# A change to a kernel

A Trainium2 kernel in raw Bass. Each change is traced through the code before it is run; then its result is given, and at the end why.

## The kernel

This version passes the check below. Parts that the changes do not touch are left out, as marked.

~~~python
from contextlib import ExitStack
import numpy as np
import concourse.bass as bass
from concourse import mybir
F32 = mybir.dt.float32
F32R = mybir.dt.float32r
BF16 = mybir.dt.bfloat16
I32 = mybir.dt.int32
I16 = mybir.dt.int16
ALU = mybir.AluOpType
ACT = mybir.ActivationFunctionType
AX = mybir.AxisListType
RMAX = bass.bass_isa.ReduceOp.max
P = 128
EPS = 1e-5
MASKED = -(2.0 ** 73)
ROUND = 1.5 * 2.0 ** 23
def wait(eng, sem, value):
    if not isinstance(value, int) or value > 0:
        eng.wait_ge(sem, value)
# ... lines 21 to 24 left out
def pipelined(eng, n, step):
# ... lines 26 to 28 left out
    if n > 4:
        with eng.Fori(1, (n - 2) // 2) as i:
# ... lines 31 to 34 left out
def pipelined_deep(eng, n, step):
    step(None, None, 0, 1, 1)
    step(None, 0, 1, 2, 0)
    step(0, 1, 2, 3, 1)
    if n > 4:
        with eng.Fori(1, n // 2 - 1) as i:
            step(2 * i - 1, 2 * i, 2 * i + 1, 2 * i + 2, 0)
            step(2 * i, 2 * i + 1, 2 * i + 2, 2 * i + 3, 1)
# ... lines 43 to 48 stand in the diff
            k = 6 * i + m - lag
            if not ends or 0 <= k < n:
                f(k, 2 * i + (m - lag) // 3, (m - lag) % 6)
    for m in range(6):
        at(0, m, True)
    if n > 12:
        with eng.Fori(1, n // 6 - 1) as i:
            for m in range(6):
                at(i, m, False)
    for m in range(6 + max(lag for lag, _ in stages)):
        at(n // 6 - 1, m, True)
class Core:
# ... lines 61 to 68 left out
    def sb(self, name, shape, dt):
        return self.stack.enter_context(self.nc.sbuf_tensor(name, shape, dt))
    def sem(self, name):
        if self.sems is not None:
            self.sems.append(self.nc.alloc_semaphore(name=name))
            return self.sems[-1]
        return self.stack.enter_context(self.nc.semaphore(name))
def load_and_prepare(nc, dram, T, bank):
    NB = T["batches"]
    with ExitStack() as stack:
        core = Core(nc, stack)
# ... lines 80 to 102 left out
        def _(act):
            act.wait_ge(w_in, 16 * len(weights))
            nc.scalar.copy(T["wv"][0][:, :], wv[:, :]).then_inc(wv_hi, 1)
            nc.scalar.copy(T["gate_up"][0][:, :, :, :], gu[:, :, :, :]).then_inc(gu_hi, 1)
            for k in range(4):
                act.wait_ge(qk_done, k + 1)
                nc.scalar.copy(T["m"][:, 4 * k:4 * k + 4, :], bank[k][:, :].rearrange("p (h c) -> p h c", h=4)).then_inc(qk_kept, 1)
            act.wait_ge(prepared, 1)
        @block.tensor
        def _(pe):
            pe.wait_ge(w_in, 16 * len(weights))
            for h in range(16):
                mm = pe.matmul(bank[h // 4][:, (h % 4) * P:(h % 4 + 1) * P], wq[:, h, :], wk[:, h, :], start=True, stop=True)
                if h % 4 == 3:
                    mm.then_inc(qk_done, 1)
        @block.vector
        def _(dve):
# ... lines 120 to 127 left out
            nc.vector.tensor_copy(T["identb"][:, :], T["ident"][:, :])
            nc.vector.tensor_copy(T["onerow"][:, :, :], T["ident"][:, 0:16].unsqueeze(2).to_broadcast([P, 16, P]))
            nc.vector.tensor_copy(T["onerow_f"][:, :], T["ident"][:, 0:1].to_broadcast([P, P]))
# ... lines 131 to 133 left out
            nc.vector.tensor_tensor(T["gate_up"][1][:, :, :, :], gu[:, :, :, :], T["gate_up"][0][:, :, :, :].bitcast(F32),
                                    ALU.subtract).then_inc(prepared, 1)
            statistics(3)
def row_scales(nc, name, jobs):
    with ExitStack() as stack:
        core = Core(nc, stack)
# ... lines 140 to 143 left out
        first = core.sb(name + "_first", [P, n], F32)
        step = core.sem(name + "_vector_step")
# ... lines 146 to 149 left out
        def _(dve):
# ... lines 151 to 156 left out
            for stats, mean, rstd, p, twice in jobs:
# ... lines 158 to 162 left out
                then(nc.vector.tensor_tensor(v, stats[0:p, :, 2], stats[0:p, :, 5], ALU.add))
                then(nc.vector.tensor_scalar(gap, gap, 0.25, EPS, ALU.mult, ALU.add))
                then(nc.vector.scalar_tensor_tensor(v, v, 1.0 / P, gap, ALU.mult, ALU.add))
                nc.vector.tensor_scalar(v, v, 0.0, None, ALU.add).then_inc(var_ready, 1)
                roots += 1
                dve.wait_ge(rooted, roots)
                if not twice:
                    then(nc.vector.reciprocal(rstd[0:p, :, 0], r))
                    continue
                then(nc.vector.reciprocal(f, r))
                then(nc.vector.tensor_scalar(v, v, -EPS, None, ALU.add))
                then(nc.vector.tensor_tensor(v, v, f, ALU.mult))
                then(nc.vector.tensor_tensor(v, v, f, ALU.mult))
                nc.vector.tensor_scalar(v, v, EPS, None, ALU.add).then_inc(var_ready, 1)
                roots += 1
                dve.wait_ge(rooted, roots)
                then(nc.vector.reciprocal(r, r))
                then(nc.vector.tensor_tensor(rstd[0:p, :, 0], r, f, ALU.mult))
        @block.scalar
        def _(act):
            roots = 0
            for stats, mean, rstd, p, twice in jobs:
                for _ in range(1 + twice):
                    roots += 1
                    act.wait_ge(var_ready, roots)
                    nc.scalar.activation(root[0:p, :], var[0:p, :], ACT.Sqrt).then_inc(rooted, 1)
# ... lines 189 to 484 stand in the diff
    with ExitStack() as stack:
        core = Core(nc, stack)
        xT_all = core.sb("f0_xT_all", [P, NG, 512], F32)
        above = core.sb("f0_weight", [P, NB, 16], F32)
        share = core.sb("f0_share", [P, NB, 1], F32)
        with ExitStack() as s:
            route_all(nc, Core(nc, s), T, bank, xT_all, above, share)
        rows_r = core.sb("f0_expert_rows_r", [48, 4, P], F32R)
# ... lines 493 to 500 left out
        zeroed = core.sem("f0_zeroed")
# ... lines 502 to 514 left out
        y_done = core.sem("f0_y_done")
        x_ready = core.sem("f0_x_ready")
        COMB, GATE, UP, SPREAD, Y = bank[0], bank[2:4], bank[4:6], (bank[1], bank[6]), bank[7]
        block = stack.enter_context(nc.Block())
        @block.gpsimd
        def _(pool):
            nc.gpsimd.memset(combine[:, :, :, :], 0.0).then_inc(zeroed, 1)
        @block.vector
        def _(dve):
            dve.wait_ge(zeroed, 1)
            def add(b):
                dve.wait_ge(y_done, b + 1)
                for k in range(4):
                    nc.vector.tensor_tensor(T["x"][:, 4 * b + k, :], Y[:, k * P:(k + 1) * P], T["x"][:, 4 * b + k, :], ALU.add).then_inc(x_ready, 1)
            def statistics(b):
                dve.wait_ge(x_ready, 4 * b + 4)
                for k in range(4):
                    nc.vector.bn_stats(T["x_stats"][:, 4 * b + k, :], T["x"][:, 4 * b + k, :])
            def weigh(b, j, p):
                dve.wait_ge(hidden_done, 6 * b + j + 1)
                dve.wait_ge(spread_done, 4 * b + j - 1)
                nc.vector.tensor_tensor(hidden[:, p, j, :], SPREAD[j % 2][:, :], hidden[:, p, j, :], ALU.mult).then_inc(weighed_done, 1)
            def hide(b, j, p):
# ... lines 538 to 544 left out
                if j == 0:
                    wait(dve, y_done, b - 1)
                nc.vector.tensor_tensor(hidden[:, p, j, :], UP[j % 2][:, :], silu[:, j % 2, :], ALU.mult).then_inc(hidden_done, 1)
            def step(late, b, n, t, p):
# ... lines 549 to 551 left out
                if n is not None:
                    wait(dve, comb_turned, n)
                    nc.vector.tensor_tensor(combine[:, :, 0:3, :], above[:, bass.ds(4 * n, 4), :].unsqueeze(2).to_broadcast([P, 4, 3, 16]),
                                            share[:, bass.ds(4 * n, 4), :].unsqueeze(3).to_broadcast([P, 4, 3, 16]), ALU.mult).then_inc(comb_ready, 1)
# ... lines 556 to 609 left out
        def _(pe):
# ... lines 611 to 625 left out
            def down(b, k, p):
# ... lines 627 to 630 left out
                for j in range(6):
                    mm = pe.matmul(Y[:, k * P:(k + 1) * P], hidden[:, p, j, k * P:(k + 1) * P], T["down"][:, j, :],
# ... lines 633 to 635 left out
            def step(late, b, n, t, p):
                for j in range(6):
# ... lines 638 to 641 left out
                    if n is not None and j == 1:
                        pe.wait_ge(comb_ready, n + 1)
                        wait(pe, comb_lo_ready, n)
                        for k in range(4):
                            mm = pe.transpose(COMB[:, k * P:(k + 1) * P], combine[:, k, :, :].rearrange("p r e -> p (r e)"), T["ident"][:, :])
                        mm.then_inc(comb_turned, 1)
            pipelined_deep(pe, NG, step)
def route_all(nc, core, T, bank, xT_all, above, share):
    NB = T["batches"]
    NG = NB // 4
    BIG = 1e30
    xn = core.sb("fr_xn", [P, 2, 4, P], F32)
# ... lines 654 to 665 left out
    xn_ready = core.sem("fr_xn_ready")
    turned = core.sem("fr_turned")
# ... lines 668 to 672 left out
    TURN, LOGITS = bank[0:2], bank[2:4]
    with nc.Block() as block:
# ... lines 675 to 690 left out
        def _(pe):
            def step(b, n, p):
                q = 1 - p
                if n is not None:
                    pe.wait_ge(xn_ready, 2 * n + 2)
                    wait(pe, xT_kept, n - 1)
                    for k in range(4):
                        mm = pe.transpose(TURN[q][:, k * P:(k + 1) * P], xn[:, q, k, :], T["ident"][:, :])
                    mm.then_inc(turned, 1)
                if b is not None:
                    pe.wait_ge(xT_ready, b + 1)
                    wait(pe, score_ready, b - 1)
                    for k in range(4):
                        mm = pe.matmul(LOGITS[p][:, 16 * k:16 * k + 16], xT[:, p, k * P:(k + 1) * P], T["router"][:, :], start=True, stop=True)
# ... lines 705 to 708 left out
            def step(b, n, p):
                if n is None:
                    return
                wait(pool, turned, n - 1)
                rows, wide = bass.ds(4 * n, 4), [P, 4, P]
                nc.gpsimd.tensor_tensor(xn[:, 1 - p, :, :], T["x"][:, rows, :], T["mean"][:, rows, :].to_broadcast(wide), ALU.subtract).then_inc(xn_ready, 1)
                pool.wait_ge(xn_ready, 2 * n + 1)
                nc.gpsimd.tensor_tensor(xn[:, 1 - p, :, :], xn[:, 1 - p, :, :], T["rstd"][:, rows, :].to_broadcast(wide), ALU.mult).then_inc(xn_ready, 1)
            pipelined(pool, NG, step)
        @block.vector
        def _(dve):
# ... lines 720 to 727 left out
            def route(H, score, biased, left, top8, over, tie, above, share, hi2, lo2, best, second, third):
# ... lines 729 to 760 left out
                kept = rank[:, :].unsqueeze(2).to_broadcast([P, 4 * H, 4])
# ... lines 762 to 793 left out
            for part in range(4):
                H = NB // 4
# ... lines 796 to 799 left out
def attention1(nc, dram, T, bank):
    NB = T["batches"]
    S = 77
    BLOCKS = ((0, P), (P, S))
    J = P + S
    SCALE = 64 ** -0.5
    with ExitStack() as stack:
        core = Core(nc, stack)
        ctx = core.sb("a1_ctx", [S, 2, P], F32)
        xn = core.sb("a1_xn", [P, P], F32)
# ... lines 810 to 815 left out
        v1 = core.sb("a1_v_and_one", [P, 2, 2, 16, 65], F32)
        negmax = core.sb("a1_negmax", [P, 16], F32)
        shift = core.sb("a1_shift", [P, 2, P], BF16)
        probs = core.sb("a1_probs", [P, 2, 2, 512], F32)
        rden = core.sb("a1_rden", [P, 4], F32)
        o = core.sb("a1_o", [P, 16, 64], F32)
        oT = core.sb("a1_oT", [P, 8, P], F32)
        ctx_in = [core.sem(f"a1_ctx_in{k}") for k in range(2)]
        zeroed = core.sem("a1_zeroed")
        cn_ready = core.sem("a1_cn_ready")
        xn_ready = core.sem("a1_xn_ready")
        turned = core.sem("a1_turned")
# ... lines 828 to 835 left out
        rough_done = core.sem("a1_rough_done")
        max_done = core.sem("a1_max_done")
        max_turned = core.sem("a1_max_turned")
        shift_ready = core.sem("a1_shift_ready")
        scores_done = core.sem("a1_scores_done")
        exp_done = core.sem("a1_exp_done")
        av_done = core.sem("a1_av_done")
        rden_done = core.sem("a1_rden_done")
        o_ready = core.sem("a1_o_ready")
        o_turned = core.sem("a1_o_turned")
        oT_ready = core.sem("a1_oT_ready")
        y_done = core.sem("a1_y_done")
        x_ready = core.sem("a1_x_ready")
        parked = core.sem("a1_parked")
        TURN, GB, VB, ROUGH, SCORES, AV = bank[0], bank[1], bank[2], bank[3:5], bank[5:7], bank[7]
# ... lines 851 to 858 left out
            def load(b, k):
                sp.wait_ge(cn_ready, b - 1)
                sp.dma_start(ctx[:, k, :], dram["ctx"][b]).then_inc(ctx_in[k], 16)
# ... lines 862 to 878 left out
            def keep_max(n, k):
                dve.wait_ge(rough_done, 8 * n + k + 1)
                if k == 0:
                    wait(dve, max_turned, n)
                nc.vector.tensor_reduce(negmax[:, 2 * k:2 * k + 2], ROUGH[k % 2][:, :].rearrange("p (h j) -> p h j", h=2)[:, :, 0:J],
                                        AX.X, ALU.max, negate=True).then_inc(max_done, 1)
# ... lines 885 to 893 left out
            def turn_rows(t, p):
                wait(dve, turned, t)
                nc.vector.tensor_scalar(xn[:, :], T["x"][:, t, :], T["mean"][:, t, :], T["rstd"][:, t, :],
                                        ALU.subtract, ALU.mult).then_inc(xn_ready, 1)
                wait(dve, ctx_in[p], t * 8 + 16 - 8 * p)
                nc.vector.tensor_scalar(cn[:, :], ctx[:, p, :], T["ctx_mean"][0:S, t, :], T["ctx_rstd"][0:S, t, :],
                                        ALU.subtract, ALU.mult).then_inc(cn_ready, 1)
# ... lines 901 to 911 left out
            def low_queries(n, c, q):
                dve.wait_ge(g_hi_ready, 4 * n + c + 1)
                nc.vector.tensor_tensor(g_lo[:, q, 512 * c:512 * c + 512], GB[:, :], g_hi[:, q, 512 * c:512 * c + 512].bitcast(F32),
                                        ALU.subtract).then_inc(g_lo_ready, 1)
# ... lines 916 to 952 left out
            def exponential(b, c, k):
                rows = BLOCKS[k][1]
                act.wait_ge(scores_done, 8 * b + 2 * c + k + 1)
                wait(act, av_done, 4 * b + c - 1 if c else 4 * b)
                nc.scalar.activation(probs[0:rows, c % 2, k, :], SCORES[k][0:rows, :], ACT.Exp, scale=SCALE).then_inc(exp_done, 1)
            def turn_o(b, half):
                act.wait_ge(o_turned, 2 * b + half + 1)
                if half == 0:
                    wait(act, y_done, b)
                nc.scalar.copy(oT[:, 4 * half:4 * half + 4, :], VB[:, :].rearrange("p (k t) -> p k t", k=4)).then_inc(oT_ready, 1)
# ... lines 963 to 971 left out
            def high_rows(t, b, p):
                act.wait_ge(kv_ready, 2 * t + 2)
                if b is not None:
                    act.wait_ge(scores_done, 8 * b + 8)
                nc.scalar.copy(kv_hi[:, p, :], kv[:, :]).then_inc(kv_hi_ready, 1)
# ... lines 977 to 1034 left out
            def rough(n, k, q):
                pe.wait_ge(g_hi_ready, 4 * n + k // 2 + 1)
                wait(pe, max_done, 8 * n + max(k - 1, 0))
                for i in range(2):
                    h = 2 * k + i
                    mm = pe.matmul(ROUGH[k % 2][:, 256 * i:256 * i + 256], g_hi[:, q, h * P:(h + 1) * P], kv_hi[:, q, :], start=True, stop=True)
                mm.then_inc(rough_done, 1)
            def weigh(b, c, p):
                pe.wait_ge(exp_done, 8 * b + 2 * c + 2)
                wait(pe, o_ready, 4 * b + c)
                if c == 0:
                    pe.wait_ge(v_kept, 4 * b + 4)
                for i in range(4):
                    for k, (_, rows) in enumerate(BLOCKS):
                        mm = pe.matmul(AV[:, 65 * i:65 * i + 65], probs[0:rows, c % 2, k, i * P:(i + 1) * P],
                                       v1[0:rows, p, k, 4 * c + i, :], start=(k == 0), stop=(k == 1))
                mm.then_inc(av_done, 1)
# ... lines 1052 to 1064 left out
            def turn_rows(t):
                pe.wait_ge(xn_ready, t + 1)
                pe.wait_ge(cn_ready, t + 1)
                wait(pe, x_ready, t - 2)
                pe.transpose(TURN[:, 0:P], xn[:, :], T["ident"][:, :])
                pe.transpose(TURN[:, P:J], cn[:, :], T["ident"][0:S, 0:S]).then_inc(turned, 1)
# ... lines 1071 to 1116 left out
        core = Core(nc, stack)
# ... lines 1118 to 1138 left out
    NB = T["batches"]
    with ExitStack() as stack:
        core = Core(nc, stack)
        raw = [core.sb(f"f1_{n}_raw", [P, 12, 32], F32) for n in ("gate", "up", "down")]
        step = core.sb("f1_weight_step", [P, 3, 12], F32)
        inverse = core.sb("f1_weight_inverse", [P, 3, 12], F32)
        turned = core.sb("f1_weight_turned", [P, 2, 3, P], F32)
        w_in = core.sem("f1_weights_in")
        zeroed = core.sem("zeroed")
        chain = core.sem("f1_weight_step_done")
        turn_done = core.sem("f1_weight_turn_done")
        kept = core.sem("f1_weight_kept")
# ... lines 1151 to 1207 left out
    NB = T["batches"]
    NG = NB // 4
    with ExitStack() as kept:
        core = Core(nc, kept)
        W = T["ffn1"]
# ... lines 1213 to 1237 left out
        core = Core(nc, stack)
        step = core.sem("fp_peak_step")
# ... lines 1240 to 1253 left out
def quantise_x(nc, T, W, bank, codes, peaks, scales):
    NG = codes.shape[1]
    with ExitStack() as stack:
        core = Core(nc, stack)
        xn = core.sb("fq_xn", [P, 2, 4, P], F32)
# ... lines 1259 to 1264 left out
        scaled = core.sem("fq_scaled")
        rounded = core.sem("fq_rounded")
        turned = core.sem("fq_turned")
        kept = core.sem("fq_codes_kept")
# ... lines 1269 to 1273 left out
        TURN, OUT = bank[0:2], bank[2:8]
# ... lines 1275 to 1308 left out
            def step(b, n, p):
                if n is None:
                    return
                wait(pool, scaled, n - 1)
                rows, wide = bass.ds(4 * n, 4), [P, 4, P]
                nc.gpsimd.tensor_tensor(xn[:, 1 - p, :, :], T["x"][:, rows, :], T["mean"][:, rows, :].to_broadcast(wide), ALU.subtract).then_inc(centred, 1)
                pool.wait_ge(centred, n + 1)
                nc.gpsimd.tensor_tensor(xn[:, 1 - p, :, :], xn[:, 1 - p, :, :], T["rstd"][:, rows, :].to_broadcast(wide), ALU.mult).then_inc(normal, 1)
# ... lines 1317 to 1325 left out
            def step(late, b, n, t, p):
                if n is not None:
                    if late is not None:
                        wait(act, product_done, 6 * late + 6)
                    act.wait_ge(xq_ready, n + 1)
                    nc.scalar.copy(hi[:, 1 - p, :], xq[:, 1 - p, :]).then_inc(hi_ready, 1)
                if t is not None:
                    keep(t, p)
# ... lines 1334 to 1360 left out
def gate_and_up(nc, T, W, bank, codes, spare, peaks, scales, gated, up, round_col):
    NG = codes.shape[1]
    with ExitStack() as stack:
        core = Core(nc, stack)
# ... lines 1365 to 1385 left out
        GATE, UP = bank[0:3], bank[3:6]
# ... lines 1387 to 1403 left out
            def scale(k, g, m):
                dve.wait_ge(sig_ready, k + 1)
                nc.vector.tensor_scalar(sig[:, m % 3, :], sig[:, m % 3, :], 65536.0, ROUND, ALU.mult, ALU.add).then_inc(scaled_ready, 1)
# ... lines 1407 to 1469 left out
        core = Core(nc, stack)
# ... lines 1471 to 1476 left out
        o_ready = core.sem("fm_o_ready")
# ... lines 1478 to 1505 left out
        core = Core(nc, stack)
# ... lines 1507 to 1511 left out
        y_done = core.sem("fp_y_done")
# ... lines 1513 to 1515 left out
        Y = bank[0:2]
# ... lines 1517 to 1531 left out
            def add(b, p):
                turn = 8 * (b - p)
                dve.wait_ge(y_done, b + 1)
                wait(dve, stored[p], turn)
                dve.wait_ge(x_in[p], turn + 16)
                nc.vector.tensor_tensor(y[:, p, :, :], Y[p][:, :].rearrange("p (k c) -> p k c", k=4), x[:, p, :, :], ALU.add).then_inc(sum_ready, 1)
            def step(b, n, p):
                if n is not None:
                    quantised(n, 1 - p)
                if b is not None:
                    add(b, p)
# ... lines 1543 to 1559 left out
            def load(g, p):
                sp.dma_start(x[:, p, :, :], rows(dram["x_parked"], g)).then_inc(x_in[p], 16)
# ... lines 1562 to 1576 left out
    NB = dram["x"].shape[0]
    with ExitStack() as top:
        core = Core(nc, top)
        bank = [top.enter_context(nc.psum_tensor(f"bank{k}", [P, 512], F32)) for k in range(8)]
        T = {
            "batches": NB,
            "x": core.sb("x", [P, max(NB, 64), P], F32),
            "ident": core.sb("ident", [P, P], F32),
            "identb": core.sb("identb", [P, P], BF16),
            "x_stats": core.sb("x_stats", [P, NB, 6], F32),
            "ctx_stats": core.sb("ctx_stats", [P, NB, 6], F32),
            "mean": core.sb("x_mean", [P, NB, 1], F32),
            "ctx_mean": core.sb("ctx_mean", [P, NB, 1], F32),
            "rstd": core.sb("x_rstd", [P, NB, 1], F32),
# ... lines 1591 to 1599 left out
                "headmask": core.sb("headmask", [P, 4], F32),
                "groupmask": core.sb("groupmask", [P, 4], F32),
# ... lines 1602 to 1605 left out
                "onerow_f": core.sb("onerow_f", [P, P], F32),
# ... lines 1607 to 1611 left out
                "w_out0": core.sb("w_out0", [P, P], F32),
                "bout_row": core.sb("bout_row", [P, P], F32),
# ... lines 1614 to 1640 left out
def kernel(**inputs):
# ... lines 1642 to 1671 left out
    dram = {k: nc.dram_tensor(f"in_{k}", v.shape, _mybir.dt.from_np(v.dtype), kind="ExternalInput").ap() for k, v in arrays.items()}
# ... lines 1673 to 1677 left out
~~~

## The check

Each version is built for the chip and then run in the instruction-level simulator with its race detector on. The run must end, and the outputs must be finite and agree with the reference within bounds. A version can fail by a data race, a semaphore race, a deadlock, NaN or inf, wrong values, a read of memory that it has not written, or a refusal by the build. The simulator fills memory that was never written with NaN and refuses most reads of bytes that still belong to an earlier tile.

## Change 1, to the kernel above

~~~diff
--- before.py
+++ after.py
@@ -43,6 +43,17 @@
     step(n - 3, n - 2, n - 1, None, 0)
     step(n - 2, n - 1, None, None, 1)
     step(n - 1, None, None, None, 0)
+def pipelined_by_four(eng, n, step):
+    def at(m, k):
+        step(*(i if not isinstance(i, int) or 0 <= i < n else None for i in (m - 2, m - 1, m, m + 1)), k)
+    for m in range(4):
+        at(m, m)
+    if n > 8:
+        with eng.Fori(1, n // 4 - 1) as i:
+            for k in range(4):
+                at(4 * i + k, k)
+    for m in range(n - 4, n + 2):
+        at(m, m % 4)
 def staggered(eng, n, stages):
     def at(i, m, ends):
         for lag, f in stages:
@@ -189,296 +200,287 @@
 def attention0(nc, dram, T, bank):
     NB = T["batches"]
     S = 77
-    SP = 78
+    W = 4 * S
     D = 128
     SCALE = float(1.0 / np.sqrt(np.float32(D)))
     with ExitStack() as stack:
         core = Core(nc, stack, clear=True)
-        ctx = core.sb("a0_ctx", [S, 2, D], F32)
-        mask = core.sb("a0_mask", [P, 2, S], I32)
+        ctx = core.sb("a0_ctx", [S, 4, D], F32)
+        mask = core.sb("a0_mask", [P, 4, S], I32)
         maskb = core.sb("a0_mask_bias", [P, 2, S], BF16)
         xn = core.sb("a0_xn", [P, D], F32)
-        q_hi = core.sb("a0_q_hi", [P, 2, 4, P], F32R)
-        q_lo = core.sb("a0_q_lo", [P, 2, 4, P], F32R)
-        q_f = core.sb("a0_q_f", [P, 4, P], F32)
-        k_hi = core.sb("a0_k_hi", [P, 2, SP], F32R)
-        k_lo = core.sb("a0_k_lo", [P, 2, SP], F32R)
-        k_apart = core.sb("a0_k_apart", [P, 2, 4 * SP], F32R)
-        v1 = core.sb("a0_v_and_one", [S, 2, 16, 9], F32)
-        ones = core.sb("a0_ones", [S, 16, 8], F32)
-        negmax = core.sb("a0_negmax", [P, 16], F32)
-        bias = core.sb("a0_bias", [P, 2, 16, SP], BF16)
-        groups = core.sb("a0_groups", [P, 4, SP], F32)
-        any_key = core.sb("a0_any_key", [P, 1], F32)
-        scale_q = core.sb("a0_query_scale", [P, 1], F32)
-        probs = core.sb("a0_probs", [S, 4, 512], F32)
+        q_hi = core.sb("a0_q_hi", [P, 2, P], F32R)
+        q_lo = core.sb("a0_q_lo", [P, 2, P], F32R)
+        k_hi = core.sb("a0_k_hi", [P, S], F32R)
+        k_lo = core.sb("a0_k_lo", [P, S], F32R)
+        kb_hi = core.sb("a0_k_by_head_hi", [P, 2, W], F32R)
+        kb_lo = core.sb("a0_k_by_head_lo", [P, 2, W], F32R)
+        heads = core.sb("a0_heads", [P, 4, S], F32)
+        v = core.sb("a0_v_by_head", [S, 4, 4, D + 8], F32)
+        ones = core.sb("a0_ones", [S, 4, 4, 8], F32)
+        negmax = core.sb("a0_negmax", [P, 16], BF16)
+        probs = core.sb("a0_probs", [P, 2, 16, S], F32)
+        den = core.sb("a0_den", [P, 16], F32)
         rden = core.sb("a0_rden", [P, 16], F32)
-        o = core.sb("a0_o", [P, D], F32)
+        turnedP = core.sb("a0_turned_probs", [S, 2, 4, 512], F32)
         oT = core.sb("a0_oT", [P, P], F32)
-        ctx_in = [core.sem(f"a0_ctx_in{k}") for k in range(2)]
-        mask_in = [core.sem(f"a0_mask_in{k}") for k in range(2)]
+        ctx_in = [core.sem(f"a0_ctx_in{k}") for k in range(4)]
+        mask_in = [core.sem(f"a0_mask_in{k}") for k in range(4)]
         zeroed = core.sem("a0_zeroed")
         mask_ready = core.sem("a0_mask_ready")
         v_ready = core.sem("a0_v_ready")
         xn_ready = core.sem("a0_xn_ready")
-        qk_turned = core.sem("a0_qk_turned")
-        blocked = core.sem("a0_blocked")
+        turned = core.sem("a0_turned")
         q_hi_ready = core.sem("a0_q_hi_ready")
         k_hi_ready = core.sem("a0_k_hi_ready")
         q_lo_ready = core.sem("a0_q_lo_ready")
         k_lo_ready = core.sem("a0_k_lo_ready")
-        apart_ready = core.sem("a0_k_apart_ready")
-        rough_done = core.sem("a0_rough_done")
+        kb_ready = core.sem("a0_k_by_head_ready")
+        masked = core.sem("a0_masked")
         max_done = core.sem("a0_max_done")
-        scale_step = core.sem("a0_query_scale_step")
-        bias_ready = core.sem("a0_bias_ready")
-        scores_done = core.sem("a0_scores_done")
+        shifted = core.sem("a0_shifted")
         exp_done = core.sem("a0_exp_done")
+        den_done = core.sem("a0_den_done")
+        rden_done = core.sem("a0_rden_done")
+        scaled = core.sem("a0_probs_scaled")
+        probs_turned = core.sem("a0_probs_turned")
+        kept = core.sem("a0_turned_probs_kept")
         av_done = core.sem("a0_av_done")
-        rden_done = core.sem("a0_rden_done")
-        o_ready = core.sem("a0_o_ready")
-        o_turned = core.sem("a0_o_turned")
         oT_ready = core.sem("a0_oT_ready")
         y_done = core.sem("a0_y_done")
         x_ready = core.sem("a0_x_ready")
         ctx_stat_done = core.sem("a0_ctx_stat_done")
-        TURN, ROUGH, AV, SCORES = bank[0], bank[1:3], bank[3], bank[4:8]
-        YT = TURN[:, 256:384]
+        TURN, PT, AV, SCORES = bank[0], bank[1:3], bank[3], bank[4:8]
+        Y = AV[:, 128:256]
         block = stack.enter_context(nc.Block())
         @block.sync
         def _(sp):
             def load(b, k, first):
                 if not first:
-                    wait(sp, v_ready, b - 1)
-                    wait(sp, ctx_stat_done, b - 1)
-                    wait(sp, qk_turned, b - 1)
-                    wait(sp, mask_ready, b - 1)
+                    wait(sp, v_ready, b - 3)
+                    wait(sp, ctx_stat_done, b - 3)
+                    wait(sp, turned, b - 3)
+                    wait(sp, mask_ready, b - 3)
                 sp.dma_start(ctx[:, k, :], dram["ctx"][b]).then_inc(ctx_in[k], 16)
                 sp.dma_start(mask[:, k, :], dram["mask"][b]).then_inc(mask_in[k], 16)
-            load(0, 0, True)
-            load(1, 1, True)
-            with sp.Fori(1, NB // 2) as pair:
-                b = 2 * pair
-                load(b, 0, False)
-                load(b + 1, 1, False)
+            for k in range(4):
+                load(k, k, True)
+            with sp.Fori(1, NB // 4) as i:
+                for k in range(4):
+                    load(4 * i + k, k, False)
         @block.gpsimd
         def _(pool):
-            nc.gpsimd.memset(v1[:, :, :, :], 1.0).then_inc(zeroed, 1)
-            nc.gpsimd.memset(groups[:, :, :], 0.0).then_inc(zeroed, 1)
-            nc.gpsimd.memset(ones[:, :, :], 1.0).then_inc(zeroed, 1)
+            nc.gpsimd.memset(v[:, :, :, :], 0.0).then_inc(zeroed, 1)
+            nc.gpsimd.memset(ones[:, :, :, :], 1.0).then_inc(zeroed, 1)
+            nc.gpsimd.memset(heads[:, :, :], 0.0).then_inc(zeroed, 1)
             pool.wait_ge(zeroed, 3)
-            def biases(n, i, q, b):
-                pool.wait_ge(max_done, 4 * n + i + 1)
-                if b is not None and i == 0:
-                    pool.wait_ge(scores_done, 4 * b)
-                nc.gpsimd.tensor_tensor(bias[:, q, 4 * i:4 * i + 4, 0:S], maskb[:, q, :].unsqueeze(1).to_broadcast([P, 4, S]),
-                                        negmax[:, 4 * i:4 * i + 4].unsqueeze(2).to_broadcast([P, 4, S]), ALU.add).then_inc(bias_ready, 1)
-            def prepare(t, p):
-                pool.wait_ge(ctx_in[p], t * 8 + 16 - 8 * p)
-                wait(pool, av_done, 4 * (t - 1))
-                nc.gpsimd.tensor_tensor(v1[:, p, :, 0:8], ctx[:, p, :].rearrange("s (h d) -> s h d", h=16),
-                                        ones[:, :, :], ALU.mult).then_inc(v_ready, 1)
-            def set_apart(t, p):
+            nc.gpsimd.tensor_tensor(heads[:, :, :], heads[:, :, :], T["headmask"][:, :].unsqueeze(2).to_broadcast([P, 4, S]), ALU.add).then_inc(zeroed, 1)
+            pool.wait_ge(zeroed, 4)
+            def by_head(t, p):
+                wait(pool, masked, 4 * (t - 1))
                 pool.wait_ge(k_hi_ready, t + 1)
-                wait(pool, rough_done, 4 * (t - 1))
-                nc.gpsimd.tensor_tensor(k_apart[:, p, :].rearrange("p (g s) -> p g s", g=4)[:, :, 0:S], k_hi[:, p, 0:S].bitcast(F32).unsqueeze(1).to_broadcast([P, 4, S]),
-                                        groups[:, :, 0:S], ALU.mult).then_inc(apart_ready, 1)
-            def step(late, b, n, t, p):
-                if n is not None:
-                    for i in range(4):
-                        biases(n, i, 1 - p, b)
+                nc.gpsimd.tensor_tensor(kb_hi[:, p, :].rearrange("p (i s) -> p i s", i=4), k_hi[:, :].bitcast(F32).unsqueeze(1).to_broadcast([P, 4, S]),
+                                        heads[:, :, :], ALU.mult).then_inc(kb_ready, 1)
+                pool.wait_ge(k_lo_ready, t + 1)
+                nc.gpsimd.tensor_tensor(kb_lo[:, p, :].rearrange("p (i s) -> p i s", i=4), k_lo[:, :].bitcast(F32).unsqueeze(1).to_broadcast([P, 4, S]),
+                                        heads[:, :, :], ALU.mult).then_inc(kb_ready, 1)
+            def values(t, k):
+                pool.wait_ge(ctx_in[k], 4 * (t - k) + 16)
+                wait(pool, av_done, t - 3)
+                diagonal = v[:, k, :, :].rearrange("s i c -> s (i c)")[:, 0:4 * (D + 8)].rearrange("s (i c) -> s i c", i=4)[:, :, 0:D]
+                nc.gpsimd.tensor_tensor(diagonal.rearrange("s i (g c) -> s i g c", g=4)[:, :, :, 0:8],
+                                        ctx[:, k, :].rearrange("s (g i c) -> s i g c", g=4, i=4),
+                                        ones[:, :, :, :], ALU.mult).then_inc(v_ready, 1)
+            def scale(n, half, p):
+                pool.wait_ge(rden_done, 2 * n + half + 1)
+                h = slice(8 * half, 8 * half + 8)
+                nc.gpsimd.tensor_tensor(probs[:, p, h, :], probs[:, p, h, :], rden[:, h].unsqueeze(2).to_broadcast([P, 8, S]), ALU.mult).then_inc(scaled, 1)
+            def step(late, last, n, t, k):
                 if t is not None:
-                    set_apart(t, p)
-                    prepare(t, p)
-            for p in range(2):
-                nc.gpsimd.tensor_tensor(k_apart[:, p, :].rearrange("p (g s) -> p g s", g=4), groups[:, :, :], groups[:, :, :], ALU.mult).then_inc(zeroed, 1)
-            pool.wait_ge(zeroed, 5)
-            nc.gpsimd.tensor_tensor(groups[:, :, :], groups[:, :, :], T["groupmask"][:, :].unsqueeze(2).to_broadcast([P, 4, SP]), ALU.add).then_inc(zeroed, 1)
-            pool.wait_ge(zeroed, 6)
-            prepare(0, 0)
-            set_apart(0, 0)
-            pipelined_deep(pool, NB, step)
+                    by_head(t, (k + 1) % 2)
+                if n is not None:
+                    scale(n, 0, k % 2)
+                    scale(n, 1, k % 2)
+                if t is not None:
+                    values(t, (k + 1) % 4)
+            by_head(0, 0)
+            values(0, 0)
+            pipelined_by_four(pool, NB, step)
         @block.vector
         def _(dve):
-            dve.wait_ge(zeroed, 3)
-            def mask_rows(t, p):
-                wait(dve, mask_in[p], t * 8 + 16 - 8 * p)
-                wait(dve, rough_done, 4 * (t - 1))
-                wait(dve, bias_ready, 4 * (t - 1))
-                nc.vector.tensor_scalar(maskb[:, p, :], mask[:, p, :], 0.0, MASKED, ALU.is_equal, ALU.mult).then_inc(mask_ready, 1)
-                dve.wait_ge(mask_ready, t + 1)
-                nc.vector.tensor_reduce(any_key[:, :], maskb[:, p, :], AX.X, ALU.max).then_inc(scale_step, 1)
+            dve.wait_ge(zeroed, 4)
             def normal_rows(t):
-                dve.wait_ge(scale_step, 2 * t + 1)
-                nc.vector.tensor_scalar(scale_q[:, :], any_key[:, :], 0.0, T["rstd"][:, t, :], ALU.is_equal, ALU.mult).then_inc(scale_step, 1)
-                dve.wait_ge(scale_step, 2 * t + 2)
-                wait(dve, qk_turned, t)
-                nc.vector.tensor_scalar(xn[:, :], T["x"][:, t, :], T["mean"][:, t, :], scale_q[:, :], ALU.subtract, ALU.mult).then_inc(xn_ready, 1)
-            def block_rows(t):
-                dve.wait_ge(qk_turned, t + 1)
-                wait(dve, q_lo_ready, t)
-                wait(dve, q_hi_ready, t)
-                nc.vector.tensor_tensor(q_f[:, :, :], TURN[:, 0:P].unsqueeze(1).to_broadcast([P, 4, P]),
-                                        T["headmask"][:, :].unsqueeze(2).to_broadcast([P, 4, P]), ALU.mult).then_inc(blocked, 1)
-            def low_queries(t, p, b):
-                if b is not None:
-                    dve.wait_ge(scores_done, 4 * b + 4)
+                wait(dve, turned, t)
+                nc.vector.tensor_scalar(xn[:, :], T["x"][:, t, :], T["mean"][:, t, :], T["rstd"][:, t, :], ALU.subtract, ALU.mult).then_inc(xn_ready, 1)
+            def mask_rows(t, k):
+                dve.wait_ge(mask_in[k], 4 * (t - k) + 16)
+                wait(dve, masked, 4 * (t - 1))
+                nc.vector.tensor_scalar(maskb[:, k % 2, :], mask[:, k, :], 0.0, MASKED, ALU.is_equal, ALU.mult).then_inc(mask_ready, 1)
+            def ctx_statistics(t, k):
+                dve.wait_ge(ctx_in[k], 4 * (t - k) + 16)
+                nc.vector.bn_stats(T["ctx_stats"][0:S, t, :], ctx[:, k, :]).then_inc(ctx_stat_done, 1)
+            def low_keys(t):
+                dve.wait_ge(k_hi_ready, t + 1)
                 dve.wait_ge(q_hi_ready, t + 1)
-                nc.vector.tensor_tensor(q_lo[:, p, :, :], q_f[:, :, :], q_hi[:, p, :, :].bitcast(F32), ALU.subtract).then_inc(q_lo_ready, 1)
-            def low_keys(t, p):
-                dve.wait_ge(k_hi_ready, t + 1)
-                nc.vector.tensor_tensor(k_lo[:, p, 0:S], TURN[:, P:P + S], k_hi[:, p, 0:S].bitcast(F32), ALU.subtract).then_inc(k_lo_ready, 1)
-            def ctx_statistics(t, p):
-                wait(dve, ctx_in[p], t * 8 + 16 - 8 * p)
-                nc.vector.bn_stats(T["ctx_stats"][0:S, t, :], ctx[:, p, :]).then_inc(ctx_stat_done, 1)
-            def keep_max(n, i):
-                dve.wait_ge(rough_done, 4 * n + i + 1)
-                nc.vector.tensor_reduce(negmax[:, 4 * i:4 * i + 4], ROUGH[i % 2][:, 0:4 * SP].rearrange("p (g s) -> p g s", g=4)[:, :, 0:S],
+                wait(dve, kb_ready, 2 * t)
+                nc.vector.tensor_tensor(k_lo[:, :], TURN[:, P:P + S], k_hi[:, :].bitcast(F32), ALU.subtract).then_inc(k_lo_ready, 1)
+            def low_queries(t, p):
+                dve.wait_ge(q_hi_ready, t + 1)
+                wait(dve, masked, 4 * (t - 1))
+                nc.vector.tensor_tensor(q_lo[:, p, :], TURN[:, 0:P], q_hi[:, p, :].bitcast(F32), ALU.subtract).then_inc(q_lo_ready, 1)
+            def keep_max(n, g):
+                dve.wait_ge(masked, 4 * n + g + 1)
+                nc.vector.tensor_reduce(negmax[:, 4 * g:4 * g + 4], SCORES[g][:, 0:W].rearrange("p (i s) -> p i s", i=4),
                                         AX.X, ALU.max, negate=True).then_inc(max_done, 1)
-            def normalise(b):
-                dve.wait_ge(av_done, 4 * b + 4)
-                av = AV[:, 0:144].rearrange("p (h d) -> p h d", h=16)
-                nc.vector.reciprocal(rden[:, :], av[:, :, 8]).then_inc(rden_done, 1)
-                dve.wait_ge(rden_done, b + 1)
-                wait(dve, o_turned, b)
-                nc.vector.tensor_tensor(o[:, :].rearrange("p (h d) -> p h d", h=16), av[:, :, 0:8],
-                                        rden[:, :].unsqueeze(2).to_broadcast([P, 16, 8]), ALU.mult).then_inc(o_ready, 1)
-            def step(late, b, n, t, p):
+            def invert(n, half, p):
+                h = slice(8 * half, 8 * half + 8)
+                dve.wait_ge(exp_done, 4 * n + 2 * half + 2)
+                nc.vector.tensor_reduce(den[:, h], probs[:, p, h, :], AX.X, ALU.add).then_inc(den_done, 1)
+                dve.wait_ge(den_done, 2 * n + half + 1)
+                nc.vector.reciprocal(rden[:, h], den[:, h]).then_inc(rden_done, 1)
+            def add(b):
+                dve.wait_ge(y_done, b + 1)
+                nc.vector.tensor_tensor(T["x"][:, b, :], Y, T["x"][:, b, :], ALU.add).then_inc(x_ready, 1)
+                dve.wait_ge(x_ready, b + 1)
+                nc.vector.bn_stats(T["x_stats"][:, b, :], T["x"][:, b, :])
+            def step(late, last, n, t, k):
                 if t is not None:
-                    mask_rows(t, p)
-                if late is not None:
-                    normalise(late)
+                    normal_rows(t)
+                    mask_rows(t, (k + 1) % 4)
+                    ctx_statistics(t, (k + 1) % 4)
                 if n is not None:
                     keep_max(n, 0)
                 if t is not None:
-                    normal_rows(t)
-                    ctx_statistics(t, p)
+                    low_keys(t)
                 if n is not None:
                     keep_max(n, 1)
+                if t is not None:
+                    low_queries(t, (k + 1) % 2)
+                if n is not None:
+                    keep_max(n, 2)
+                    keep_max(n, 3)
+                    invert(n, 0, k % 2)
+                    invert(n, 1, k % 2)
                 if late is not None:
-                    dve.wait_ge(y_done, late + 1)
-                    nc.vector.tensor_tensor(T["x"][:, late, :], TURN[:, 384:512], T["x"][:, late, :], ALU.add).then_inc(x_ready, 1)
-                if t is not None:
-                    block_rows(t)
-                if n is not None:
-                    keep_max(n, 2)
-                if late is not None:
-                    dve.wait_ge(x_ready, late + 1)
-                    nc.vector.bn_stats(T["x_stats"][:, late, :], T["x"][:, late, :])
-                if n is not None:
-                    keep_max(n, 3)
-                if t is not None:
-                    low_queries(t, p, b)
-                    low_keys(t, p)
+                    add(late)
+            normal_rows(0)
             mask_rows(0, 0)
-            normal_rows(0)
             ctx_statistics(0, 0)
-            block_rows(0)
-            low_queries(0, 0, None)
-            low_keys(0, 0)
-            pipelined_deep(dve, NB, step)
+            low_keys(0)
+            low_queries(0, 0)
+            pipelined_by_four(dve, NB, step)
         @block.scalar
         def _(act):
             nc.scalar.preload_act_table(ACT.Exp)
-            act.wait_ge(zeroed, 3)
-            def exponential(b, g):
-                act.wait_ge(scores_done, 4 * b + g + 1)
-                wait(act, av_done, 4 * (b - 1) + g + 1)
-                nc.scalar.activation(probs[:, g, :], SCORES[g][0:S, :], ACT.Exp, scale=SCALE).then_inc(exp_done, 1)
-            def high_rows(t, b, p):
-                act.wait_ge(blocked, t + 1)
-                if b is not None:
-                    act.wait_ge(scores_done, 4 * b + 4)
-                nc.scalar.copy(k_hi[:, p, 0:S], TURN[:, P:P + S]).then_inc(k_hi_ready, 1)
-                nc.scalar.copy(q_hi[:, p, :, :], q_f[:, :, :]).then_inc(q_hi_ready, 1)
-            def step(late, b, n, t, p):
-                if b is not None:
-                    exponential(b, 0)
-                if late is not None:
-                    act.wait_ge(o_turned, late + 1)
-                    wait(act, y_done, late)
-                    nc.scalar.copy(oT[:, :], YT).then_inc(oT_ready, 1)
-                if b is not None:
-                    for g in range(1, 4):
-                        exponential(b, g)
+            act.wait_ge(zeroed, 4)
+            def high_rows(t, p):
+                act.wait_ge(turned, t + 1)
+                wait(act, kb_ready, 2 * t)
+                nc.scalar.copy(k_hi[:, :], TURN[:, P:P + S]).then_inc(k_hi_ready, 1)
+                wait(act, masked, 4 * (t - 1))
+                nc.scalar.copy(q_hi[:, p, :], TURN[:, 0:P]).then_inc(q_hi_ready, 1)
+            def exponential(n, g, p):
+                act.wait_ge(shifted, 4 * n + g + 1)
+                wait(act, probs_turned, 4 * (n - 2) + g + 1)
+                nc.scalar.activation(probs[:, p, 4 * g:4 * g + 4, :], SCORES[g][:, 0:W].rearrange("p (i s) -> p i s", i=4),
+                                     ACT.Exp, scale=SCALE).then_inc(exp_done, 1)
+            def keep_probs(m, g, p):
+                act.wait_ge(probs_turned, 4 * m + g + 1)
+                wait(act, av_done, m - 1)
+                nc.scalar.copy(turnedP[:, p, g, :], PT[g % 2][0:S, :]).then_inc(kept, 1)
+            def keep_outputs(m):
+                act.wait_ge(av_done, m + 1)
+                wait(act, y_done, m)
+                nc.scalar.copy(oT[:, :], AV[:, 0:128]).then_inc(oT_ready, 1)
+            def step(late, last, n, t, k):
                 if t is not None:
-                    high_rows(t, b, p)
-            high_rows(0, None, 0)
-            pipelined_deep(act, NB, step)
+                    high_rows(t, (k + 1) % 2)
+                for g in range(4):
+                    if n is not None:
+                        exponential(n, g, k % 2)
+                    if last is not None:
+                        keep_probs(last, g, 1 - k % 2)
+                    if g == 2 and late is not None:
+                        keep_outputs(late)
+            high_rows(0, 0)
+            pipelined_by_four(act, NB, step)
         @block.tensor
         def _(pe):
-            pe.wait_ge(zeroed, 3)
-            def turn_rows(t, p):
+            pe.wait_ge(zeroed, 4)
+            def turn_rows(t, k):
                 pe.wait_ge(xn_ready, t + 1)
-                pe.wait_ge(ctx_in[p], t * 8 + 16 - 8 * p)
+                pe.wait_ge(ctx_in[k], 4 * (t - k) + 16)
+                wait(pe, q_lo_ready, t)
                 wait(pe, k_lo_ready, t)
-                wait(pe, x_ready, t - 2)
                 pe.transpose(TURN[:, 0:P], xn[:, :], T["ident"][:, :])
-                pe.transpose(TURN[:, P:P + S], ctx[:, p, :], T["ident"][0:S, 0:S]).then_inc(qk_turned, 1)
-            def scores(b, p):
-                wait(pe, exp_done, 4 * b)
-                pe.wait_ge(q_lo_ready, b + 1)
-                pe.wait_ge(k_lo_ready, b + 1)
-                for k, q, first in ((k_hi, q_hi, True), (k_hi, q_lo, False), (k_lo, q_hi, False)):
+                pe.transpose(TURN[:, P:P + S], ctx[:, k, :], T["ident"][0:S, 0:S]).then_inc(turned, 1)
+            def scores(n, p):
+                wait(pe, exp_done, 4 * n)
+                pe.wait_ge(q_lo_ready, n + 1)
+                pe.wait_ge(kb_ready, 2 * n + 2)
+                for q, kb, first in ((q_hi, kb_hi, True), (q_hi, kb_lo, False), (q_lo, kb_hi, False)):
                     for g in range(4):
                         d = slice(32 * g, 32 * g + 32)
-                        pe.matmul(SCORES[g][0:S, :], k[d, p, 0:S], q[d, p, :, :], start=first, stop=False)
-                pe.wait_ge(bias_ready, 4 * b + 4)
+                        pe.matmul(SCORES[g][:, 0:W], q[d, p, :], kb[d, p, :], start=first, stop=False)
+                pe.wait_ge(mask_ready, n + 1)
                 for g in range(4):
-                    for i in range(4):
-                        mm = pe.matmul(SCORES[g][0:S, i * P:(i + 1) * P], bias[:, p, 4 * i + g, 0:S],
-                                       T["identb"][:, :], start=False, stop=(i == 3))
-                    mm.then_inc(scores_done, 1)
-            def rough(n, i, q):
-                if i == 0:
-                    pe.wait_ge(q_hi_ready, n + 1)
-                    pe.wait_ge(apart_ready, n + 1)
-                    pe.wait_ge(mask_ready, n + 1)
-                wait(pe, max_done, 4 * n + i - 1 if i else 4 * n)
-                pe.matmul(ROUGH[i % 2][:, 0:4 * SP], q_hi[:, q, i, :], k_apart[:, q, :], start=True, stop=False)
-                pe.matmul(ROUGH[i % 2][:, 0:4 * SP].rearrange("p (g s) -> p g s", g=4)[:, :, 0:S], T["identb"][:, :],
-                          maskb[:, q, :].unsqueeze(1).to_broadcast([P, 4, S]), start=False, stop=True).then_inc(rough_done, 1)
-            def weigh(b, g, p):
-                pe.wait_ge(exp_done, 4 * b + g + 1)
-                if g == 0:
-                    wait(pe, o_ready, b)
-                    pe.wait_ge(v_ready, b + 1)
+                    pe.matmul(SCORES[g][:, 0:W].rearrange("p (i s) -> p i s", i=4), T["identb"][:, :],
+                              maskb[:, p, :].unsqueeze(1).to_broadcast([P, 4, S]), start=False, stop=True).then_inc(masked, 1)
+            def shift(n, g):
+                pe.wait_ge(max_done, 4 * n + g + 1)
+                pe.matmul(SCORES[g][:, 0:W].rearrange("p (i s) -> p i s", i=4), T["identb"][:, :],
+                          negmax[:, 4 * g:4 * g + 4].unsqueeze(2).to_broadcast([P, 4, S]), start=False, stop=True).then_inc(shifted, 1)
+            def turn_probs(m, g, p):
+                pe.wait_ge(scaled, 2 * m + g // 2 + 1)
+                wait(pe, kept, 4 * m + g - 1)
                 for i in range(4):
-                    h = 4 * g + i
-                    mm = pe.matmul(AV[:, 9 * h:9 * h + 9], probs[:, g, i * P:(i + 1) * P], v1[:, p, h, :], start=True, stop=True)
-                mm.then_inc(av_done, 1)
-            def turn_o(b, n):
-                pe.wait_ge(o_ready, b + 1)
-                wait(pe, oT_ready, b)
-                wait(pe, x_ready, b)
-                if n is not None:
-                    pe.wait_ge(k_lo_ready, n + 1)
-                pe.transpose(YT, o[:, :], T["ident"][:, :]).then_inc(o_turned, 1)
-            def project(b):
-                pe.wait_ge(oT_ready, b + 1)
-                pe.matmul(TURN[:, 384:512], T["onerow_f"][:, :], T["bout_row"][:, :], start=True, stop=False)
-                pe.matmul(TURN[:, 384:512], oT[:, :], T["w_out0"][:, :], start=False, stop=True).then_inc(y_done, 1)
-            def step(late, b, n, t, p):
-                q = 1 - p
-                if b is not None:
-                    scores(b, p)
+                    mm = pe.transpose(PT[g % 2][0:S, i * P:(i + 1) * P], probs[:, p, 4 * g + i, :], T["ident"][:, :])
+                mm.then_inc(probs_turned, 1)
+            def weigh(m, half, k):
+                if half == 0:
+                    pe.wait_ge(kept, 4 * m + 4)
+                    pe.wait_ge(v_ready, m + 1)
+                    wait(pe, oT_ready, m)
+                    wait(pe, x_ready, m)
+                for i in range(2 * half, 2 * half + 2):
+                    for g in range(4):
+                        at = i * D + 32 * g
+                        mm = pe.matmul(AV[32 * g:32 * g + 32, 0:128], v[:, k, :, :].rearrange("s i c -> s (i c)")[:, at:at + 32],
+                                       turnedP[:, k % 2, g, i * P:(i + 1) * P], start=(i == 0), stop=(i == 3))
+                if half == 1:
+                    mm.then_inc(av_done, 1)
+            def project(m):
+                pe.wait_ge(oT_ready, m + 1)
+                pe.matmul(Y, T["onerow_f"][:, :], T["bout_row"][:, :], start=True, stop=False)
+                pe.matmul(Y, oT[:, :], T["w_out0"][:, :], start=False, stop=True).then_inc(y_done, 1)
+            def step(late, last, n, t, k):
+                if n is not None:
+                    scores(n, k % 2)
+                if t is not None:
+                    turn_rows(t, (k + 1) % 4)
+                if last is not None:
+                    turn_probs(last, 0, 1 - k % 2)
+                    turn_probs(last, 1, 1 - k % 2)
+                if n is not None:
+                    shift(n, 0)
                 if late is not None:
-                    turn_o(late, n)
-                if n is not None:
-                    rough(n, 0, q)
-                    rough(n, 1, q)
+                    weigh(late, 0, (k + 2) % 4)
+                if n is not None:
+                    shift(n, 1)
+                if last is not None:
+                    turn_probs(last, 2, 1 - k % 2)
+                if n is not None:
+                    shift(n, 2)
+                if late is not None:
+                    weigh(late, 1, (k + 2) % 4)
+                if last is not None:
+                    turn_probs(last, 3, 1 - k % 2)
+                if n is not None:
+                    shift(n, 3)
                 if late is not None:
                     project(late)
-                if t is not None:
-                    turn_rows(t, p)
-                if n is not None:
-                    rough(n, 2, q)
-                    rough(n, 3, q)
-                if b is not None:
-                    for g in range(4):
-                        weigh(b, g, p)
             turn_rows(0, 0)
-            pipelined_deep(pe, NB, step)
+            pipelined_by_four(pe, NB, step)
 def ffn0(nc, T, bank):
     NB = T["batches"]
     NG = NB // 4
~~~

### Trace

1. The diff in order.
 - `pipelined_by_four`: a new driver giving `step(m-2, m-1, m, m+1, k)`.
 - Buffers: `ctx`, `mask` and `v` get four slots. `kb_hi`/`kb_lo`, `probs` and `turnedP` get two. `k_hi`, `k_lo`, `den`, `rden`, `negmax` (now BF16) and `oT` have one.
 - Banks: TURN=0, PT=1:3, AV=3 with `Y` at columns 128:256, SCORES=4:8.
 - Semaphores: `masked`, `shifted`, `scaled`, `probs_turned`, `kept` and others replace the rough and bias ones.
 - All six engine streams of `attention0` are rewritten. The no-key query scale is removed.

2. Driver. With n=16, m runs 0..3, the Fori gives i=1,2 so m=4..11, then 12..17. At m=0 the tuple is (None, None, 0, 1); at m=15, t=16 becomes None; at m=17 only late=15 is left. Each index is visited once in each role.

3. DMA slots. Batch t=4i+k waits for `4 * (t - k) + 16`, which is 16(i+1), the count of exactly i+1 loads on that slot's own semaphore. For k=3 in a step, t=4i+4 in slot 0 asks 16(i+2), also right. A reload of b waits `v_ready`, `ctx_stat_done`, `turned` and `mask_ready` at b-3, so all four readers of b-4 are done.

4. TURN bank. Could ScalarE and VectorE read it together? `low_keys` waits both `k_hi_ready` and `q_hi_ready` at t+1, after both ScalarE copies. `turn_rows(t)` waits `q_lo_ready` and `k_lo_ready` at t. No two engines meet in bank 0.

5. Single `k_hi`, `k_lo`. The copy into `k_hi` waits `kb_ready, 2 * t`, so both Pool products of t-1 are complete. `low_keys(t-1)` read it before `turned` reached t+1. `k_lo` has the same `kb_ready` wait. `q_hi`, `q_lo`, `kb` and `maskb` have two slots, and each writer of t waits `masked, 4 * (t - 1)`, which covers `scores(t-2)`; the Trainium skill says matmuls complete in program order, so the last masking matmul covers the earlier ones.

6. Score layout. `kb` is k times `headmask` column i, contracted over rows 32g..32g+31, giving head 4g+i at columns 77i of SCORES[g]. W=308 fp32 is 1232 bytes, within one 2 KiB bank. Different row tiles write different banks, 4 to 7.

7. Accumulation through `masked` and `shift`. VectorE reads a group, then TensorE adds with `start=False`. The Trainium skill's PSUM page says only TensorE changes the written-bits, `last_mm` has no effect, and a synchronised mid-group read is allowed. Bits stay set, so `negmax` is added. `shift(n,g)` waits `max_done`, the exponential waits `shifted`, and `scores(n)` waits `exp_done, 4 * n`. Bank access is serial.

8. Does dropping `scale_q` harm a row without keys? Adding -2^73 to ordinary scores gives exactly -2^73 in fp32, since the spacing there is far larger than a score. `negmax` is 2^73, exact in BF16; the sum is 0 and all weights are equal. With some keys, masked ones go to exp of a huge negative, 0. BF16 rounding of the shift cancels in `den`, which sums the same `probs`.

9. Single `rden`. Could `reciprocal(n)` overwrite what Pool still reads for n-1? `invert(n,0)` needs the exponential of (n,1), hence `shift(n,1)`, which TensorE issues after `turn_probs(n-1,0)` waited `scaled` 2(n-1)+1. `invert(n,1)` needs `shift(n,3)`, after `turn_probs(n-1,3)` waited 2(n-1)+2. So both halves are ordered through TensorE's waits.

10. `probs` and transposes. Exponential (n,g) waits `probs_turned, 4 * (n - 2) + g + 1`, so slot n%2 has been transposed, after scaling and summing. PT[g%2] is rewritten only after `kept` 4m+g-1, which includes the copy two groups earlier. `turnedP` waits `av_done, m - 1`, so `weigh(m-2)` is done. `weigh` waits `kept, 4 * m + 4`.

11. `v` placement. The writer's position is 136i+32g+c = 128i+32g+8i+c, at most 511 of 544. `weigh` takes 32 columns from 128i+32g, so head 4g+i sits at columns 8i..8i+7 and the rest are the memset zeros. The slice is [77,32] and `turnedP` is [77,128], output [32,128] at partition 32g. Slot reuse waits `av_done, t - 3`, so `weigh(t-4)` is complete.

12. AV bank. The four groups g are open together, but in different quadrants, whose zero regions are independent. `Y` starts only after `oT_ready, m + 1`, so its clearing hurts no open group. The next `weigh` waits `oT_ready, m` and `x_ready, m`, so ScalarE and VectorE have both read. The result is already channels by tokens, as `oT` needs.

13. Deadlock, middle step m=5. TensorE: scores(5), rows(6), turn(4,0), turn(4,1), shift 0, weigh(3,0), shift 1, turn(4,2), shift 2, weigh(3,1), turn(4,3), shift 3, project(3). Turn(4,2) needs ScalarE's keep(4,0), issued after the exponential of group 0, which needs only shift 0. Turn(4,3) needs keep(4,1), after shift 1. `keep_outputs(3)` at g=2 needs weigh(3,1), which precedes turn(4,3). Pool's by_head(6) needs `low_keys(6)`, which follows keep_max(5,0) and ScalarE's rows(6). VectorE's remaining maxima need only `masked`; its `add(3)` is last. The cycle does not close. At m=0, the prelude supplies `kb_ready` 2 and `turned` 1; at m=16 and 17 only counts of batches up to 15 are asked.

14. Legality. No Pool operand is in PSUM; VectorE takes one PSUM input at most. Pool's first use of `heads` in `by_head` follows `zeroed` 4. `negmax` in BF16 is SBUF output of a max reduction, not an addition; the sum in `den` is F32. Whether the builder objects to a BF16 max output is not shown.

15. Space. The listed buffers grow from about 34 KB to about 49 KB per partition, largely `turnedP` (16384) and `v` (8704). The total cannot be formed, as NB is not printed; `attention1` prints a 16640-byte `v1` plus double-buffered wide query tiles, so this stage need not be the largest.

16. Weighing. No fault is found. The riskiest new access is the single `rden`, closed by `pe.wait_ge(scaled, 2 * m + g // 2 + 1)` ahead of the later shifts. Remaining doubts are the BF16 reduction and the mid-group read. The forecast is a pass.

Verdict before the run: it passes the check (chance of passing: 80 in 100).

### Result

The version was refused by the build.

~~~text
RuntimeError: I-1912: start=False matmul into bank4 outside an open accumulation group in that PSUM bank (none started, already stopped, or the data belongs to another group): missing start=True?
~~~

## Trying a fix

The check refuses a `start=False` matmul into bank4, which is `SCORES[0]`, because no accumulation group is open there. In the new `attention0`, `scores(0, 0)` opens the group with the `q_hi` by `kb_hi` matmul, `start=first`. The other two products keep it open, but the mask matmul carries `start=False, stop=True` and closes it. TensorE then issues `shift(0, 0)`, which adds `negmax` to the same 308 columns with `start=False`, outside any group. The added `shift` made the mask matmul the last but one of its group, while its flag still names it the last. Step 7 judged only the chip's written-bits. The repair tried here keeps one group open from `start=first` to `shift`. Opening a new group in `shift` would overwrite the scores, so the mask matmul's `stop` is the place.

~~~diff
--- before.py
+++ after.py
@@ -426,5 +426,5 @@
                 for g in range(4):
                     pe.matmul(SCORES[g][:, 0:W].rearrange("p (i s) -> p i s", i=4), T["identb"][:, :],
-                              maskb[:, p, :].unsqueeze(1).to_broadcast([P, 4, S]), start=False, stop=True).then_inc(masked, 1)
+                              maskb[:, p, :].unsqueeze(1).to_broadcast([P, 4, S]), start=False, stop=False).then_inc(masked, 1)
             def shift(n, g):
                 pe.wait_ge(max_done, 4 * n + g + 1)
~~~

Each score bank now has one group, opened by `start=first` and closed by `shift`, so its `start=False` is accepted. No count or buffer changes. The new risk is that `keep_max` reads the bank while the group is open; the chip allows it once synchronised, and `masked` does that, but the check may object. Faults hidden so far could be the four interleaved groups of `weigh` in one bank, or the BF16 maximum. A pass is somewhat likelier than not. Chance of passing: 62 in 100.

The patched version stopped with an error in the simulator.

~~~text
RuntimeError: Attempt to read from psum tensor bank4 but that data is in the middle of an accumulation group. 
~~~

### A second try, on top of the first

The first cause was right but its patch fell short: bank4 then held an open group, and its next reader met it. `keep_max(0, 0)` waits `masked`, then its `tensor_reduce` reads `SCORES[0]`, whose group the patched mask matmul leaves open until `shift`. With the matmuls written as here, the check refuses such a read, and refuses to reopen a stopped group without `start=True`, which would overwrite. So TensorE cannot add `negmax` after the maximum has been taken. The repair tried here closes the group at the mask and adds the maximum by another engine. VectorE may write fp32 in PSUM and already holds `negmax`, so it adds it in place and increments `shifted`. The removed matmuls also ordered the single `rden` behind `turn_probs`; `invert` must therefore wait for `scaled` of the previous batch itself, at `2 * n + half - 1`.

~~~diff
--- before.py
+++ after.py
@@ -333,7 +333,11 @@
                 nc.vector.tensor_reduce(negmax[:, 4 * g:4 * g + 4], SCORES[g][:, 0:W].rearrange("p (i s) -> p i s", i=4),
                                         AX.X, ALU.max, negate=True).then_inc(max_done, 1)
+                dve.wait_ge(max_done, 4 * n + g + 1)
+                nc.vector.tensor_tensor(SCORES[g][:, 0:W].rearrange("p (i s) -> p i s", i=4), SCORES[g][:, 0:W].rearrange("p (i s) -> p i s", i=4),
+                                        negmax[:, 4 * g:4 * g + 4].unsqueeze(2).to_broadcast([P, 4, S]), ALU.add).then_inc(shifted, 1)
             def invert(n, half, p):
                 h = slice(8 * half, 8 * half + 8)
                 dve.wait_ge(exp_done, 4 * n + 2 * half + 2)
+                wait(dve, scaled, 2 * n + half - 1)
                 nc.vector.tensor_reduce(den[:, h], probs[:, p, h, :], AX.X, ALU.add).then_inc(den_done, 1)
                 dve.wait_ge(den_done, 2 * n + half + 1)
@@ -426,9 +430,5 @@
                 for g in range(4):
                     pe.matmul(SCORES[g][:, 0:W].rearrange("p (i s) -> p i s", i=4), T["identb"][:, :],
-                              maskb[:, p, :].unsqueeze(1).to_broadcast([P, 4, S]), start=False, stop=False).then_inc(masked, 1)
-            def shift(n, g):
-                pe.wait_ge(max_done, 4 * n + g + 1)
-                pe.matmul(SCORES[g][:, 0:W].rearrange("p (i s) -> p i s", i=4), T["identb"][:, :],
-                          negmax[:, 4 * g:4 * g + 4].unsqueeze(2).to_broadcast([P, 4, S]), start=False, stop=True).then_inc(shifted, 1)
+                              maskb[:, p, :].unsqueeze(1).to_broadcast([P, 4, S]), start=False, stop=True).then_inc(masked, 1)
             def turn_probs(m, g, p):
                 pe.wait_ge(scaled, 2 * m + g // 2 + 1)
@@ -462,20 +462,12 @@
                     turn_probs(last, 0, 1 - k % 2)
                     turn_probs(last, 1, 1 - k % 2)
-                if n is not None:
-                    shift(n, 0)
                 if late is not None:
                     weigh(late, 0, (k + 2) % 4)
-                if n is not None:
-                    shift(n, 1)
                 if last is not None:
                     turn_probs(last, 2, 1 - k % 2)
-                if n is not None:
-                    shift(n, 2)
                 if late is not None:
                     weigh(late, 1, (k + 2) % 4)
                 if last is not None:
                     turn_probs(last, 3, 1 - k % 2)
-                if n is not None:
-                    shift(n, 3)
                 if late is not None:
                     project(late)
~~~

Every score group is now stopped before VectorE reads it, and no later matmul joins it. The exponential still waits `shifted`, and `scores(n + 1)` still waits for all exponentials, so bank and `negmax` are free. The `scaled` wait asks only for the previous batch, whose Pool work never needs the current `invert`, so no cycle forms. Remaining risks are an order that the removed matmuls supplied unnoticed, and later faults such as the interleaved groups of `weigh`. Chance of passing: 66 in 100.

The patched version passed the check.

The pass shows that the check accepts the patched version, which was not run on a chip. It cures the fault for the check: the group is closed before `tensor_reduce` reads it, and no later matmul continues it. "TensorE cannot add `negmax`" is too strong: recomputing the scores from `start=True` would allow it. The patch gives up the shift on TensorE. "`invert` must therefore wait" is also wrong by the printed code, though the added `scaled` wait was not tested alone. ScalarE issues `keep_probs(n - 1, 0)` ahead of the exponential of (n,1), and `keep_probs(n - 1, 2)` ahead of that of (n,3). Each waits for a `turn_probs` of batch n-1 that itself waited for `scaled`, so `exp_done` already orders both halves of `rden`, and the added wait is redundant.

## Why change 1 failed

Two rules of the check decide, both taken from its messages. A `start=False` matmul written as here needs a group still open in its PSUM bank. Data in the middle of an accumulation group may not be read. With the matmuls written as here, a maximum taken between two matmuls of one group breaks one rule or the other, whatever `stop` says.

Before the change, `rough` ran `start=True, stop=False`, then `start=False, stop=True`, and `keep_max` read after that. The maximum entered `scores` through `bias`, inside a group that only its last bias matmul stopped.

On a chip. The build refuses this version, so no program exists and nothing reaches a chip.

The trace in hindsight. Step 7 visited the right place and closed it wrongly. Its statements from the PSUM page concern the written-bits and what hardware allows; the step assumed that the check tracks groups the same way. The second run shows that even a synchronised mid-group read is refused there.

It never set down the `stop=True` on the mask matmul in `scores`. By the code's own marking, VectorE's read came after the group's end. Listing start and stop per bank in issue order gives True/False, False/False, False/False, False/True, then False/True again, with no opener for the last.

Step 16 kept "the mid-group read" as a remaining doubt, yet named the single `rden` as the riskiest access.

Step 1 also miscounts: `attention0` has five engine streams (sync, gpsimd, vector, scalar, tensor), not six. Step 2 says that each index is visited once in each role, but the driver never gives index 0 as t; the calls ahead of `pipelined_by_four` do that work.

To carry over. Where a change adds a matmul with `start=False` to a PSUM bank after another engine has read it, list the start and stop flags of every matmul into that bank in issue order, and place the read in that list. A `stop=True` ahead of the new matmul leaves it without a group, and a read of that group's data before the `stop=True` meets an open one. The written-bit rules of the PSUM page do not answer for the check's own group tracking.
